# A change to a kernel

A Trainium2 kernel in raw Bass. Each change is traced through the code before it is run; then its result is given, and at the end why.

## The inputs

From the reference program:

~~~python
kernel_name = 'mk_decoder_preln_d2_seqx_r4_0a6ac5'
~~~

The reference program's inputs, by name, type and shape:

~~~text
x: float32 [8, 512, 256]
ctx_1024: float32 [8, 64, 256]
mask_BxSxS2_ff0: float32 [8, 512, 64]
L0_attn_w_attn: float32 [768, 256]
L0_attn_w_proj: float32 [256, 256]
L0_xattn_wq: float32 [256, 256]
L0_xattn_bq: float32 [256]
L0_xattn_wk: float32 [256, 256]
L0_xattn_bk: float32 [256]
L0_xattn_wv: float32 [256, 256]
L0_xattn_bv: float32 [256]
L0_xattn_wo: float32 [256, 256]
L0_xattn_bo: float32 [256]
L0_ffn_w_router: float32 [256]
L0_ffn_W_qkv: float32 [768, 256]
L0_ffn_W_out: float32 [256, 256]
L0_ffn_g1: float32 [256]
L0_ffn_g2: float32 [256]
L0_ffn_W1: float32 [682, 256]
L0_ffn_W2: float32 [682, 256]
L0_ffn_W3: float32 [256, 682]
L1_attn_qkv_w: float32 [768, 256]
L1_attn_proj_w: float32 [256, 256]
L1_attn_proj_b: float32 [256]
L1_attn_q_norm_w: float32 [16]
L1_attn_k_norm_w: float32 [16]
L1_xattn_WQ_w: float32 [256, 256]
L1_xattn_WQ_b: float32 [256]
L1_xattn_WK_w: float32 [256, 256]
L1_xattn_WK_b: float32 [256]
L1_xattn_WV_w: float32 [256, 256]
L1_xattn_WV_b: float32 [256]
L1_xattn_WO_w: float32 [256, 256]
L1_xattn_WO_b: float32 [256]
L1_ffn_w_up: float32 [8, 1024, 256]
L1_ffn_w_down: float32 [8, 256, 1024]
L1_ffn_b_up: float32 [8, 1024]
L1_ffn_b_down: float32 [8, 256]
L1_ffn_w_router: float32 [8, 256]
~~~

## The kernel

This version passes the check below. Parts that the changes do not touch are left out, as marked.

~~~python
from contextlib import ExitStack
import numpy as np
import concourse.bass as bass
from concourse import mybir
F32 = mybir.dt.float32
BF16 = mybir.dt.bfloat16
I32 = mybir.dt.int32
U32 = mybir.dt.uint32
ALU = mybir.AluOpType
ACT = mybir.ActivationFunctionType
AX = mybir.AxisListType.X
P = 128
B, S, D, H = 8, 512, 256, 16
HD = D // H
TT = S // P
KD = D // P
NG, GH = 4, 4
# ... lines 18 to 20 left out
KROWS = ROWS + 3
# ... lines 22 to 24 left out
def wait(eng, sem, value):
    if not isinstance(value, int) or value > 0:
        eng.wait_ge(sem, value)
def hold(eng, sem, value, passed):
    if not isinstance(value, int):
        eng.wait_ge(sem, value)
        eng.sem_inc(passed)
    elif value > 0:
        eng.wait_ge(sem, value)
def make_constants(nc, c):
    made = nc.alloc_semaphore("constants_made")
    with nc.Block() as block:
        @block.gpsimd
        def _(pool):
            pool.memset(c.ident[:], 0.0).then_inc(made, 1)
            pool.memset(c.causal_kq[:], 0.0).then_inc(made, 1)
# ... lines 41 to 49 stand in the diff
                               pattern=[[1, P]], channel_multiplier=-1).then_inc(made, 1)
            pool.affine_select(out=c.causal_qk[:], in_=c.causal_qk[:], compare_op=ALU.is_ge, fill=NEG, base=0,
                               pattern=[[-1, P]], channel_multiplier=1).then_inc(made, 1)
# ... lines 53 to 63 stand in the diff
    made = []
    def sem(what):
        s = nc.alloc_semaphore(f"{name}_{what}")
        made.append(s)
        return s
    with ExitStack() as ctx:
        def sb(what, shape, dt=F32):
            return ctx.enter_context(nc.sbuf_tensor(f"{name}_{what}", shape, dt))
        def ps(what, shape, dt=F32):
            return ctx.enter_context(nc.psum_tensor(f"{name}_{what}", shape, dt))
# ... lines 74 to 77 left out
        mean_var = sb("mean_var", [P, TT, 2])
        var_eps = sb("var_eps", [P, TT])
        rstd = sb("rstd", [P, TT])
        xn = sb("xn", [P, TT, D])
# ... lines 82 to 110 left out
        ready = sem("ready")
        pool_passed, dve_passed, sp_passed = sem("pool_passed"), sem("dve_passed"), sem("sp_passed")
        loaded = sem("loaded")
        x_loaded = [sem(f"x_loaded{b}") for b in range(B)] if x_in is not None else None
        scaled = sem("scaled")
        ln_stats, ln_aggr, ln_eps, ln_rstd, ln_done = (sem(s) for s in ("ln_stats", "ln_aggr", "ln_eps", "ln_rstd", "ln_done"))
        xt_full, xt_copied = sem("xt_full"), sem("xt_copied")
# ... lines 118 to 138 left out
        with nc.Block() as block:
            @block.sync
            def _(sp):
                def load_x(b):
                    sp.dma_start(c.x[:, b], x_in[b].rearrange("(t p) d -> p t d", p=P)).then_inc(x_loaded[b], 16)
# ... lines 144 to 154 left out
                def stack(b, g):
# ... lines 156 to 163 left out
                    rows = slice((g % 2) * 64, (g % 2) * 64 + 64)
                    for stk, item, which in ((q_stack, 2 * half, Q_PART), (k_stack, 2 * half + 1, K_PART)):
                        for r, part in enumerate(which):
                            sp.dma_start(stk[HD * r:HD * r + HD, GH * g:GH * g + GH, :],
                                         scratch[item, rows, part, :].rearrange("(h d) t -> d h t", d=HD)
                                         ).then_inc(stacked[g], 16)
                def place_shift(number, g):
                    hold(sp, shift_c, number, sp_passed)
                    for i in range(3):
                        sp.dma_start(q_stack[SHIFT + i:SHIFT + i + 1, GH * g:GH * g + GH, :],
                                     shift1[:, g % 2, i, :]).then_inc(shift_placed[g], 16)
                for g in range(NG):
# ... lines 176 to 183 stand in the diff
                        hold(sp, score_full, 64 * b + 16 * g + 16, sp_passed)
                        stack(b + 1, g)
# ... lines 186 to 193 stand in the diff
            def _(pool):
                pool.memset(values[:, :, :, HD:], 1.0).then_inc(ready, 1)
                pool.wait_ge(ready, 1)
                pool.memset(k_stack[SHIFT:KROWS], 1.0).then_inc(ready, 1)
                pool.wait_ge(ready, 2)
                if norm:
                    pool.memset(rms_eps[:], 1e-6).then_inc(ready, 1)
                pool.wait_ge(loaded, 16 * (5 if norm else 3))
                if norm:
                    pool.tensor_scalar(gains[:, 0:1], gains[:, 0:1], HD ** -0.5, None, ALU.mult).then_inc(scaled, 1)
                else:
                    pool.tensor_scalar(wqk[:, :, 0:D], wqk[:, :, 0:D], HD ** -0.5, None, ALU.mult).then_inc(scaled, 1)
                def layer_norm(b):
                    hold(pool, ln_aggr, 4 * b + 4, pool_passed)
                    pool.tensor_scalar(var_eps[:], mean_var[:, :, 1], 1e-5, None, ALU.add).then_inc(ln_eps, 1)
                    pool.wait_ge(ln_eps, b + 1)
                    pool.tensor_tensor(rstd[:], var_eps[:], c.minus_half[:, 0:TT], ALU.pow).then_inc(ln_rstd, 1)
                def square(b, i):
# ... lines 212 to 214 left out
                    pool.tensor_tensor(squares[:, i % 2], qk_raw[:, i], qk_raw[:, i], ALU.mult).then_inc(sq_done, 1)
# ... lines 216 to 218 left out
                def cut(b, i):
                    pool.wait_ge(part1_cut, 4 * b + i + 1)
                    pool.tensor_tensor(parts[:, i, 2], rest[:, i], parts[:, i, 1], ALU.subtract).then_inc(part2_cut, 1)
# ... lines 222 to 224 left out
                def shift(b, g):
# ... lines 226 to 229 left out
                    pool.tensor_tensor(shift1[:, g % 2, 2], shift_rest[:, g % 2], shift1[:, g % 2, 1],
                                       ALU.subtract).then_inc(shift_c, 1)
                def normalise(b, g):
                    pool.wait_ge(recip_done, 4 * b + g + 1)
                    wait(pool, e_full, 2 * b)
                    pool.tensor_tensor(o_norm[:, g], o_raw[:, g % 2], r_denom[:, g % 2], ALU.mult).then_inc(o_done, 1)
# ... lines 236 to 267 left out
            def _(act):
                act.preload_act_table_set("natural_log_exp_and_others")
                act.wait_ge(ready, 3 if norm else 2)
                def transposed(b):
                    for k in range(KD):
                        act.wait_ge(xt_full, 2 * b + k + 1)
# ... lines 274 to 364 left out
            def _(dve):
                def statistics(b):
# ... lines 367 to 371 left out
                    for t in range(TT):
# ... lines 373 to 376 left out
                        dve.bn_aggr(mean_var[:, t], stats[:, t]).then_inc(ln_aggr, 1)
                def layer_norm(b):
                    dve.wait_ge(ln_aggr, 4 * b + 4)
                    wait(dve, xt_full, 2 * b)
                    dve.wait_ge(ln_rstd, b + 1)
                    for t in range(TT):
                        dve.tensor_scalar(xn[:, t], xtile(b, t), mean_var[:, t, 0:1], rstd[:, t:t + 1],
                                          ALU.subtract, ALU.mult).then_inc(ln_done, 1)
# ... lines 385 to 432 left out
                def add(b):
                    for t in range(2):
                        dve.wait_ge(e_full, 2 * b + t + 1)
                        dst = c.x[:, b, 2 * t:2 * t + 2] if isinstance(b, int) else c.x[:, bass.ds(b, 1), 2 * t:2 * t + 2, :]
# ... lines 437 to 647 left out
def cross_attention(nc, c, name, w_q, w_k, w_v, w_o, bias_q, bias_k, bias_v, ctx_t, ctx_twice, mask_t=None):
    masked = mask_t is not None
    made = []
    S2 = ctx_t.shape[1] // B
    NP = H // 2
    def sem(what):
        s = nc.alloc_semaphore(f"{name}_{what}")
        made.append(s)
        return s
    with ExitStack() as ctx:
        def sb(what, shape, dt=F32):
            return ctx.enter_context(nc.sbuf_tensor(f"{name}_{what}", shape, dt))
        def ps(what, shape, dt=F32):
            return ctx.enter_context(nc.psum_tensor(f"{name}_{what}", shape, dt))
        wq, wk, wv = (sb(what, [P, KD, D]) for what in ("wq", "wk", "wv"))
        wo = sb("wo", [P, NG, D])
        bias = sb("bias", [P, 4])
# ... lines 665 to 668 left out
        mean_var = sb("mean_var", [P, TT, 2])
        var_eps = sb("var_eps", [P, TT])
        rstd = sb("rstd", [P, TT])
        xn = sb("xn", [P, TT, D])
# ... lines 673 to 696 left out
        ready, scaled = sem("ready"), sem("scaled")
        pool_passed, dve_passed, sp_passed = sem("pool_passed"), sem("dve_passed"), sem("sp_passed")
        loaded, ctx_loaded = sem("loaded"), sem("ctx_loaded")
        ln_stats, ln_aggr, ln_eps, ln_rstd, ln_done = (sem(s) for s in ("ln_stats", "ln_aggr", "ln_eps", "ln_rstd", "ln_done"))
        xt_full, xt_copied, qk_full = sem("xt_full"), sem("xt_copied"), sem("qk_full")
# ... lines 702 to 728 left out
        with nc.Block() as block:
            @block.sync
            def _(sp):
# ... lines 732 to 738 left out
                def load(b):
                    hold(sp, v_full, b, sp_passed)
                    src = ctx_twice[b] if isinstance(b, int) else ctx_twice[bass.ds(b, 1)].rearrange("o k p n -> (o k) p n")
# ... lines 742 to 816 left out
                def normalise(b, g):
                    pool.wait_ge(recip_done, 4 * b + g + 1)
                    wait(pool, e_full, 2 * b)
                    pool.tensor_tensor(o_norm[:, g], o_raw[:, g], r_denom[:, g], ALU.mult).then_inc(o_done, 1)
# ... lines 821 to 1125 left out
def mixture_of_depths(nc, c, w_router, w_qkv, w_o, gain1, gain2, w_1, w_2, w_3):
    made = []
    R = P
    SB = 2
    BS = B // SB
# ... lines 1131 to 1134 left out
    def sem(what):
        s = nc.alloc_semaphore(f"depths_{what}")
        made.append(s)
        return s
    with ExitStack() as ctx:
        def allocate(to):
            return (lambda what, shape, dt=F32: to.enter_context(nc.sbuf_tensor(f"depths_{what}", shape, dt)),
                    lambda what, shape, dt=F32: to.enter_context(nc.psum_tensor(f"depths_{what}", shape, dt)))
        sb, ps = allocate(ctx)
# ... lines 1144 to 1155 left out
        with ExitStack() as inner:
            sb1, ps1 = allocate(inner)
            router = sb1("router", [P, D])
            column = sb1("column", [P, P])
            before = sb1("before", [P, P])
            stats = sb1("stats", [P, TT, 6])
            mean_var = sb1("mean_var", [P, TT, 2])
            var_eps = sb1("var_eps", [P, TT])
            rstd = sb1("rstd", [P, TT])
# ... lines 1165 to 1176 left out
            ready, router_loaded = sem("ready"), sem("router_loaded")
            pool_passed, dve_passed = sem("pool_passed"), sem("dve_passed")
            ln_stats, ln_aggr, ln_eps, ln_rstd, ln_done = (sem(s) for s in ("ln_stats", "ln_aggr", "ln_eps", "ln_rstd", "ln_done"))
# ... lines 1180 to 1194 left out
            with nc.Block() as block:
# ... lines 1196 to 1207 left out
                def _(pool):
# ... lines 1209 to 1212 left out
                    pool.affine_select(out=before[:], in_=before[:], compare_op=ALU.is_gt, fill=0.0, base=0,
                                       pattern=[[-1, P]], channel_multiplier=1).then_inc(ready, 1)
# ... lines 1215 to 1239 left out
                def _(dve):
# ... lines 1241 to 1250 left out
                    def normalise(b, slot):
                        dve.wait_ge(ln_aggr, TT * b + TT)
                        wait(dve, chosen_full, b - 1)
                        wait(dve, h_added, b - 1)
                        dve.wait_ge(ln_rstd, b + 1)
                        for t in range(TT):
                            dve.tensor_scalar(h[:, slot, t], xtile(b, t), mean_var[:, t, 0:1], rstd[:, t:t + 1],
                                              ALU.subtract, ALU.mult).then_inc(ln_done, 1)
                        wait(dve, rows_full, b - 1)
                        wait(dve, counted, COUNTS * (b - 1))
                        wait(dve, scored, TT * b)
                        for t in range(TT):
                            dve.wait_ge(ln_done, TT * b + t + 1)
                            dve.scalar_tensor_tensor(product[:, t], h[:, slot, t], 1.0, router[:], ALU.mult, ALU.mult,
                                                     accum_out=score[:, slot, t:t + 1]).then_inc(scored, 1)
# ... lines 1266 to 1301 left out
                def _(pe):
                    def gather(b, slot):
                        pe.wait_ge(scored, TT * b + TT)
                        wait(pe, counted, COUNTS * (b - 1))
                        for t in range(TT):
                            last = pe.transpose(score_rows[:, slot, P * t:P * t + P], score[:, slot, t:t + 1].to_broadcast([P, P]), c.ident[:])
                        last.then_inc(rows_full, 1)
                        pe.wait_ge(picked, TT * b + TT)
                        wait(pe, back_copied, b - 1)
                        for t in range(TT):
                            last = pe.transpose(back_ps[:, slot, P * t:P * t + P], pick[:, slot, t], c.ident[:])
                        last.then_inc(back_full, 1)
                        wait(pe, sq_done, b - 1)
                        for t in range(TT):
                            last = pe.matmul(chosen_ps[:, slot, 0:D], pick[:, slot, t], h[:, slot, t], start=(t == 0), stop=(t == TT - 1))
                        last.then_inc(chosen_full, 1)
                    pairs(pe, gather)
        xT = sb("xT", [P, KD, S])
        rows = sb("rows", [P, BS, D])
# ... lines 1321 to 1337 left out
        constants, rms_done, rows_done, t_full, qk_full, v_full, v_copied = (
# ... lines 1339 to 1343 left out
        score_full, max_done, exp_done, sums_inverted, probs_scaled, turned, turned_copied = (
# ... lines 1345 to 1363 left out
        with nc.Block() as block:
# ... lines 1365 to 1461 left out
            def _(dve):
# ... lines 1463 to 1487 left out
                def attend(s):
                    for i in range(UNITS + 7):
# ... lines 1490 to 1499 left out
                        if 2 <= i <= UNITS + 1:
                            dve.wait_ge(turned, n - 1)
# ... lines 1502 to 1506 left out
                def feed_forward(s):
                    for f in range(FT):
# ... lines 1509 to 1511 left out
                        dve.tensor_tensor(gated[0:r, f], silu[0:r, f % 2], turned_ps[0:r, f % 2], ALU.mult).then_inc(gated_done, 1)
                    for i in range(BS + 1):
# ... lines 1514 to 1518 left out
                        if i >= 1:
                            q = BS * s + i - 1
                            for half in range(2):
                                dve.wait_ge(back_out, 2 * q + half + 1)
                                b = bank("back", s, 2 * (i - 1) + half)
                                dst = c.x[:, q, 2 * half:2 * half + 2]
                                dve.tensor_tensor(dst, general[:, b].rearrange("p (t d) -> p t d", t=2), dst, ALU.add).then_inc(general_read[b], 1)
# ... lines 1526 to 1539 left out
            def _(pe):
# ... lines 1541 to 1550 left out
                def turn(j):
                    pe.wait_ge(rows_done, BS * j + BS)
# ... lines 1553 to 1588 left out
                def turn_probs(n):
# ... lines 1590 to 1595 left out
                    last.then_inc(turned, 1)
# ... lines 1597 to 1666 left out
                attend(0)
                project(1)
                feed_forward(0)
                attend(1)
# ... lines 1671 to 1698 stand in the diff
        return s
    with ExitStack() as ctx:
        def sb(what, shape, dt=F32):
            return ctx.enter_context(nc.sbuf_tensor(f"experts_{what}", shape, dt))
        def ps(what, shape, dt=F32):
# ... lines 1704 to 1713 stand in the diff
        down_bias = sb("down_bias", [E, D])
        router = sb("router", [P, KD, E])
        stats = sb("stats", [P, NT, 6])
        mean_var = sb("mean_var", [P, NT, 2])
        var_eps = sb("var_eps", [P, NT])
        rstd = sb("rstd", [P, NT])
# ... lines 1720 to 1723 left out
        best, best2, place, place2, gap, odds, total, gate1, gate2 = (
            sb(what, [P, NT]) for what in ("best", "best2", "place", "place2", "gap", "odds", "total", "gate1", "gate2"))
        gates = sb("gates", [P, NT, E])
# ... lines 1727 to 1730 left out
        thresholds = sb("thresholds", [P, E, NT])
        filled_tiles = sb("filled_tiles", [P, E, NT])
        tiles = sb("tiles", [P, E])
        tile0 = sb("tile0", [P, E])
# ... lines 1735 to 1746 stand in the diff
        token_now = sb("token_now", [P, 2], U32)
        result = sb("result", [P, 2, D])
        up_ps = ps("up_ps", [P, 4, S])
        down_ps = ps("down_ps", [P, 2, S])
        turn_ps = ps("turn_ps", [P, 2, S])
        loaded, biases_loaded, weights_loaded = sem("loaded"), sem("biases_loaded"), sem("weights_loaded")
        ready, ln_stats, ln_aggr, ln_eps, ln_rstd, ln_done = (
            sem(s) for s in ("ready", "ln_stats", "ln_aggr", "ln_eps", "ln_rstd", "ln_done"))
# ... lines 1755 to 1761 stand in the diff
            sem(s) for s in ("bias_taken", "up_full", "gelu_done", "down_full", "weighted", "added"))
        sp_passed, dve_passed, pool_passed = sem("sp_passed"), sem("dve_passed"), sem("pool_passed")
        def tile_loop(eng, body):
            body(0, 0)
            body(1, 1)
            body(2, 0)
            with eng.Fori(1, (TILES - 3) // 2) as j:
                body(2 * j + 1, 1)
                body(2 * j + 2, 0)
        def expert_at(eng, i):
            cell = expert_of[0:1, i:i + 1] if isinstance(i, int) else expert_of[0:1, bass.ds(i, 1)]
            return eng.value_load(cell, min_val=0, max_val=E - 1)
# ... lines 1774 to 1780 stand in the diff
                sp.dma_start(router[:], w_router.rearrange("(k p) e -> p k e", p=P)).then_inc(loaded, 16)
                sp.dma_start(up_bias[:], b_up).then_inc(biases_loaded, 16)
# ... lines 1783 to 1807 stand in the diff
                for e in range(E):
                    pool.memset(count[:, :, e], float(e)).then_inc(ready, 1)
                pool.memset(ones[:], 1.0).then_inc(ready, 1)
                pool.memset(earlier[:], 1.0).then_inc(ready, 1)
# ... lines 1812 to 1836 stand in the diff
                    pool.indirect_dma_start(out=out.rearrange("b s d -> (b s) d"),
# ... lines 1838 to 1847 stand in the diff
                for b in range(B):
                    wait(act, logits_full, b - 1)
                    for k in range(KD):
                        act.wait_ge(xt_full, 2 * b + k + 1)
                        act.activation(xnT[:, b % 2, k], up_ps[:, (2 * b + k) % 4], ACT.Copy).then_inc(xt_copied, 1)
                act.wait_ge(logits_full, B)
# ... lines 1854 to 1859 stand in the diff
                act.preload_act_table_set("gelu_and_others")
                act.wait_ge(biases_loaded, 32)
                act.wait_ge(stored, 16 * B)
                act.wait_ge(routed, route_steps)
                def units(i, slot):
                    wait(act, gelu_done, UT * (i - 1))
                    act.activation(bias_now[:, slot], of(up_bias, expert_at(act, i)), ACT.Copy).then_inc(bias_taken, 1)
                    act.wait_ge(bias_taken, i + 1)
                    wait(act, down_full, i - 1)
                    for u in range(UT):
                        if u % 4 == 0:
                            act.wait_ge(up_full, 2 * i + u // 4 + 1)
                        act.activation(hidden[:, slot, u], up_ps[:, 2 * slot + u // 4, P * (u % 4):P * (u % 4) + P], ACT.Gelu,
                                       bias=bias_now[:, slot, u:u + 1]).then_inc(gelu_done, 1)
                tile_loop(act, units)
                units(TILES - 2, 1)
                units(TILES - 1, 0)
            @block.vector
            def _(dve):
                for b in range(B):
                    for t in range(TT):
                        dve.bn_stats(stats[:, TT * b + t], c.x[:, b, t]).then_inc(ln_stats, 1)
                for n in range(NT):
                    dve.wait_ge(ln_stats, n + 1)
# ... lines 1884 to 1897 stand in the diff
                def then(instruction):
                    nonlocal steps
                    steps += 1
                    instruction.then_inc(routed, 1)
                    dve.wait_ge(routed, steps)
                def pick(source, value, number, one_hot):
                    then(dve.tensor_reduce(value[:], source[:], AX, ALU.max))
                    then(dve.tensor_tensor(past[:], source[:], wide(value[:]), ALU.is_lt))
# ... lines 1906 to 1912 stand in the diff
                pick(logits, best2, place2, second)
                then(dve.tensor_tensor(gap[:], best2[:], best[:], ALU.subtract))
                assert steps == 12
                then(dve.tensor_tensor(chosen[:], first[:], second[:], ALU.add))
                dve.wait_ge(odds_done, 1)
                then(dve.tensor_scalar(total[:], odds[:], 1.0, None, ALU.add))
                then(dve.reciprocal(gate1[:], total[:]))
                then(dve.tensor_tensor(gate2[:], gate1[:], odds[:], ALU.mult))
                then(dve.tensor_tensor(gates[:], first[:], wide(gate1[:]), ALU.mult))
# ... lines 1922 to 1929 left out
                while span < NT:
                    then(dve.tensor_copy(running[:, 1 - at, 0:span], running[:, at, 0:span]))
                    then(dve.tensor_tensor(running[:, 1 - at, span:], running[:, at, span:], running[:, at, 0:NT - span], ALU.add))
                    at, span = 1 - at, 2 * span
                then(dve.tensor_tensor(position[:, 1:], position[:, 1:], running[:, at, 0:NT - 1], ALU.add))
                then(dve.tensor_tensor(filled_tiles[:], thresholds[:], running[:, at, NT - 1].unsqueeze(2).to_broadcast([P, E, NT]), ALU.is_lt))
                then(dve.tensor_reduce(tiles[:], filled_tiles[:], AX, ALU.add))
                for e in range(1, E):
                    then(dve.tensor_tensor(tile0[:, e:e + 1], tile0[:, e - 1:e], tiles[:, e - 1:e], ALU.add))
                then(dve.scalar_tensor_tensor(position[:], tile0[:].unsqueeze(1).to_broadcast([P, NT, E]), float(P), position[:], ALU.mult, ALU.add))
                for k, one_hot in enumerate((first, second)):
# ... lines 1941 to 1968 stand in the diff
                    dve.tensor_copy(tileT[:, slot], turn_ps[:, slot, 0:D].rearrange("p (k n) -> p k n", k=KD)).then_inc(turned_copied, 1)
                    e = expert_at(dve, i)
                    dve.tensor_copy(up_now[:, slot].rearrange("p k u -> p (k u)"), of(up, e)).then_inc(weights_copied, 1)
                def weigh(i, slot):
                    dve.wait_ge(down_full, i + 1)
                    dve.wait_ge(taken, 2 * i + 2)
                    wait(dve, added, 16 * (i - 1))
# ... lines 1976 to 1985 stand in the diff
                tile_loop(dve, tile)
                take(TILES - 1, 0)
                weigh(TILES - 2, 1)
                weigh(TILES - 1, 0)
            @block.tensor
            def _(pe):
                pe.wait_ge(loaded, 16)
                for b in range(B + 1):
                    if b < B:
                        pe.wait_ge(ln_done, TT * b + TT)
                        for k in range(KD):
# ... lines 1997 to 2000 left out
                            last.then_inc(xt_full, 1)
                    if b >= 1:
# ... lines 2003 to 2008 left out
                        last.then_inc(logits_full, 1)
# ... lines 2010 to 2012 left out
                pe.matmul(turn_ps[:, 0, 0:NT * E], ones[:], marks, start=True, stop=True).then_inc(ranks_full, 1)
                pe.wait_ge(routed, 19)
                for i in range(NT // 4):
                    wait(pe, gt_copied, i - 3)
                    for t in range(4):
                        last = pe.transpose(up_ps[0:E, i % 4, P * t:P * t + P], gates[:, 4 * i + t], c.ident[:])
# ... lines 2019 to 2032 stand in the diff
                    for k in range(KD):
                        last = pe.transpose(turn_ps[:, slot, P * k:P * k + P], tile_rows[:, slot, P * k:P * k + P], c.ident[:])
                    last.then_inc(turned, 1)
                def units(i, slot):
# ... lines 2037 to 2045 left out
                def output(i, slot):
                    e = expert_at(pe, i)
                    pe.wait_ge(gelu_done, UT * i + UT)
                    wait(pe, weighted, i - 1)
# ... lines 2050 to 2056 left out
                def tile(i, slot):
                    units(i + 1, 1 - slot)
                    turn(i + 2, slot)
                    output(i, slot)
# ... lines 2061 to 2064 left out
    nc.clear_and_free_semaphores(made)
    nc.all_engine_barrier()
class Shared:
    def __init__(self, nc, ctx):
        def sb(name, shape, dt=F32):
            return ctx.enter_context(nc.sbuf_tensor(name, shape, dt))
        self.x = sb("x_stream", [P, B, TT, D])
        self.ident = sb("ident", [P, P])
        self.ident_b = sb("ident_b", [P, P], BF16)
        self.causal_kq = sb("causal_kq", [P, P], BF16)
# ... lines 2075 to 2081 stand in the diff
        rows = np.zeros((NG, GH, 32, D), np.float32)
        rows[:, :, :HD] = w.reshape(NG, GH, HD, D)
        if bias is not None:
            rows[0, 0, HD] = bias
        return rows.reshape(NG, P, D)
# ... lines 2087 to 2117 left out
                    i["mask_t"] if masked else None)
STAGES = {
    "1": lambda nc, c, i: self_attention(nc, c, "self0", i["l0_qk"], i["l0_v"], i["l0_o"], True, x_in=i["x"]),
    "2": lambda nc, c, i: cross_stage(nc, c, "x0", i, False),
# ... lines 2122 to 2128 stand in the diff
        c = Shared(nc, ctx)
        constants_made = make_constants(nc, c)
        nc.clear_and_free_semaphores(constants_made)
        nc.all_engine_barrier()
# ... lines 2133 to 2147 left out
~~~

## The check

Each version is built for the chip and then run in the instruction-level simulator with its race detector on. The run must end, and the outputs must be finite and agree with the reference within bounds. A version can fail by a data race, a semaphore race, a deadlock, NaN or inf, wrong values, a read of memory that it has not written, or a refusal by the build. The simulator fills memory that was never written with NaN and refuses most reads of bytes that still belong to an earlier tile.

## Change 1, to the kernel above

~~~diff
--- before.py
+++ after.py
@@ -41,9 +41,7 @@
             pool.memset(c.causal_qk[:], 0.0).then_inc(made, 1)
             pool.memset(c.head_ones[:], 1.0).then_inc(made, 1)
             pool.memset(c.minus_half[:], -0.5).then_inc(made, 1)
-            pool.memset(c.slots.filling[:], 0.0).then_inc(made, 1)
-            pool.wait_ge(made, 6)
-            pool.memset(c.slots.filling[:, Slots.ID:Slots.ID + 1].bitcast(U32), Slots.NOBODY).then_inc(made, 1)
+            pool.wait_ge(made, 5)
             pool.affine_select(out=c.ident[:], in_=c.ident[:], compare_op=ALU.not_equal, fill=1.0, base=0,
                                pattern=[[-1, P]], channel_multiplier=1).then_inc(made, 1)
             pool.affine_select(out=c.causal_kq[:], in_=c.causal_kq[:], compare_op=ALU.is_ge, fill=NEG, base=0,
@@ -53,11 +51,11 @@
             view = c.head_ones[:].rearrange("p (h d) -> p h d", d=HD)
             pool.affine_select(out=view, in_=view, compare_op=ALU.is_ge, fill=0.0, base=0,
                                pattern=[[-HD, P // HD], [0, HD]], channel_multiplier=1).then_inc(made, 1)
-            pool.wait_ge(made, 11)
+            pool.wait_ge(made, 9)
             pool.affine_select(out=view, in_=view, compare_op=ALU.is_ge, fill=0.0, base=HD - 1,
                                pattern=[[HD, P // HD], [0, HD]], channel_multiplier=-1).then_inc(made, 1)
             pool.tensor_copy(c.ident_b[:], c.ident[:]).then_inc(made, 1)
-            pool.wait_ge(made, 13)
+            pool.wait_ge(made, 11)
     return [made]
 def self_attention(nc, c, name, w_qk, w_v, w_o, causal, norm_weights=None, x_in=None):
     norm = norm_weights is not None
@@ -176,8 +174,6 @@
                     stack(0, g)
                 place_shift(1, 0)
                 def sequence(b):
-                    if x_in is not None:
-                        c.slots.fill(sp, b)
                     for g in range(NG):
                         for group in ((1, 2), (), (3,), (4,))[g]:
                             place_shift(4 * b + group + 1, group % NG)
@@ -186,8 +182,6 @@
                 sequence(0)
                 with sp.Fori(1, B - 1) as b:
                     sequence(b)
-                if x_in is not None:
-                    c.slots.fill(sp, B - 1)
                 for g in (1, 2, 3):
                     place_shift(4 * (B - 1) + g + 1, g)
             @block.gpsimd
@@ -1671,28 +1665,15 @@
                 feed_forward(1)
     nc.clear_and_free_semaphores(made)
     nc.all_engine_barrier()
-class Slots:
-    E = 8
-    TILES = 2 * B * S // P + E - 1
-    FILLED = B * -(-TILES // B)
-    ID, GATES = D, D + 1
-    ROW = D + 1 + E
-    NOBODY = 1 << 20
-    def __init__(self, nc, ctx):
-        self.dram = nc.dram_tensor("expert_rows_dram", [self.FILLED, P, self.ROW], F32).ap()
-        self.filling = ctx.enter_context(nc.sbuf_tensor("filling", [P, self.ROW], F32))
-        self.filled = nc.alloc_semaphore("slots_filled")
-    def fill(self, sp, b):
-        n = self.FILLED // B
-        dst = self.dram[n * b:n * b + n] if isinstance(b, int) else self.dram[bass.ds(n * b, n)]
-        sp.dma_start(dst.rearrange("n p d -> p n d"), self.filling[:].unsqueeze(1).to_broadcast([P, n, self.ROW])).then_inc(self.filled, 16)
-def mixture_of_experts(nc, c, slots, w_router, w_up, b_up, w_down, b_down, out):
+def mixture_of_experts(nc, c, w_router, w_up, b_up, w_down, b_down, out):
     made = []
     E = w_up.shape[0]
     U = w_up.shape[2]
     UT = U // P
     NT = B * TT
-    TILES, ROW, ID, GATES = slots.TILES, slots.ROW, slots.ID, slots.GATES
+    TILES = 2 * B * S // P + E - 1
+    TABLE = TILES + 1
+    NOBODY = float(1 << 20)
     def sem(what):
         s = nc.alloc_semaphore(f"moe_{what}")
         made.append(s)
@@ -1704,10 +1685,10 @@
             return ctx.enter_context(nc.psum_tensor(f"experts_{what}", shape, dt))
         up = sb("up", [P, E, KD * U])
         down = sb("down", [P, E, UT * D])
-        ROUTING = 4
+        ROUTING = 6
         xn = down[:, 7].rearrange("p (s t d) -> p s t d", s=2, d=D)
         xnT = down[:, 6].rearrange("p (s k n) -> p s k n", s=2, n=S)
-        gatesT = down[0:E, 4:6].rearrange("e o (n p) -> e (o n) p", p=P)
+        gatesT = down[0:E, 6:8].rearrange("e o (n p) -> e (o n) p", p=P)
         up_now = c.x[:, 0:4].rearrange("p (s b) t d -> p s (b t d)", s=2).rearrange("p s (k u) -> p s k u", k=KD)
         hidden = c.x[:, 4:6].rearrange("p s t d -> p s (t d)").rearrange("p s (u n) -> p s u n", n=P)
         up_bias = sb("up_bias", [P, E, UT])
@@ -1735,12 +1716,22 @@
         position = sb("position", [P, NT, E])
         where = sb("where", [P, 2, NT])
         slot_of = sb("slot_of", [P, 2, NT], U32)
-        tile_number = sb("tile_number", [P, TILES])
-        expert = sb("expert", [P, 2, TILES])
-        expert_of = sb("expert_of", [P, TILES], U32)
-        numbers = sb("numbers", [P, NT], U32)
-        rows = sb("rows", [P, 2, TT, ROW])
-        tile_rows = sb("tile_rows", [P, 2, ROW])
+        slot_tile, slot_row = sb("slot_tile", [P, 2, NT], U32), sb("slot_row", [P, 2, NT], U32)
+        tile_of, row_of = sb("tile_of", [P, 2, NT]), sb("row_of", [P, 2, NT])
+        tile_number = sb("tile_number", [P, TABLE])
+        row_number = sb("row_number", [P, P])
+        expert = sb("expert", [P, 2, TABLE])
+        expert_of = sb("expert_of", [P, TABLE], U32)
+        numbers = sb("numbers", [P, NT])
+        row_hot = sb("row_hot", [P, 4, P])
+        tile_hot = sb("tile_hot", [P, 4, 2, TABLE])
+        table = sb("table", [P, 2, TABLE])
+        vacant = sb("vacant", [P, TABLE])
+        source, target = sb("source", [P, TABLE]), sb("target", [P, TABLE])
+        source_row, target_row = sb("source_row", [P, TABLE], U32), sb("target_row", [P, TABLE], U32)
+        rows = nc.dram_tensor("expert_rows_dram", [B * S, D], F32).ap()
+        tile_rows = sb("tile_rows", [P, 2, D])
+        source_now = sb("source_now", [P, 2], U32)
         tileT = sb("tileT", [P, 2, KD, P])
         bias_now = sb("bias_now", [P, 2, UT])
         gate_now = sb("gate_now", [P, 2])
@@ -1755,7 +1746,8 @@
         xt_full, xt_copied, logits_full, logits_copied = (sem(s) for s in ("xt_full", "xt_copied", "logits_full", "logits_copied"))
         routed, odds_done, ranks_full, gt_full, gt_copied = (sem(s) for s in ("routed", "odds_done", "ranks_full", "gt_full", "gt_copied"))
         bias_full, bias_added = sem("bias_full"), sem("bias_added")
-        rows_done, scattered, stored = sem("rows_done"), [sem(f"scattered{i}") for i in range(2)], sem("stored")
+        rows_stored, stored = [sem(f"rows_stored{i}") for i in range(2)], sem("stored")
+        hot, table_full, located = sem("hot"), sem("table_full"), sem("located")
         rows_in = [sem(f"rows_in{i}") for i in range(2)]
         turned, turned_copied, weights_copied, taken = (sem(s) for s in ("turned", "turned_copied", "weights_copied", "taken"))
         bias_taken, up_full, gelu_done, down_full, weighted, added = (
@@ -1774,7 +1766,7 @@
         def of(tensor, e):
             return tensor[:, bass.ds(e, 1)].rearrange("p o n -> p (o n)")
         assert TILES % 2 == 1
-        route_steps = 55
+        route_steps = 59
         with nc.Block() as block:
             @block.sync
             def _(sp):
@@ -1783,25 +1775,16 @@
                 sp.dma_start(down_bias[:], b_down).then_inc(biases_loaded, 16)
                 for e in range(E):
                     sp.dma_start(up[:, e].rearrange("p (k u) -> p k u", k=KD), w_up[e].rearrange("(k p) u -> p k u", p=P)).then_inc(weights_loaded, 16)
+                for b in range(B):
+                    sp.wait_ge(ln_done, TT * b + TT)
+                    sp.dma_start(rows[S * b:S * b + S].rearrange("(t p) d -> p t d", p=P), xn[:, b % 2]).then_inc(rows_stored[b % 2], 16)
                 for e in range(E):
                     if e == ROUTING:
                         sp.wait_ge(bias_full, NT // 2)
-                        sp.wait_ge(gt_copied, NT // 4)
-                        sp.wait_ge(logits_full, 1)
                     sp.dma_start(down[:, e].rearrange("p (u d) -> p u d", d=D), w_down[e].rearrange("(u p) d -> p u d", p=P)).then_inc(weights_loaded, 16)
                 for b in range(B):
                     sp.wait_ge(bias_added, 2 * b + 2)
                     sp.dma_start(out[b].rearrange("(t p) d -> p t d", p=P), c.x[:, b]).then_inc(stored, 16)
-                sp.wait_ge(scattered[0], 16 * NT)
-                sp.wait_ge(scattered[1], 16 * NT)
-                def fetch(i, slot):
-                    hold(sp, turned, i - 1, sp_passed)
-                    hold(sp, taken, 2 * (i - 1), sp_passed)
-                    src = slots.dram[i] if isinstance(i, int) else slots.dram[bass.ds(i, 1)].rearrange("o p d -> (o p) d")
-                    sp.dma_start(tile_rows[:, slot], src).then_inc(rows_in[slot], 16)
-                tile_loop(sp, fetch)
-                fetch(TILES - 2, 1)
-                fetch(TILES - 1, 0)
                 sp.wait_ge(stored, 16 * B)
             @block.gpsimd
             def _(pool):
@@ -1812,25 +1795,24 @@
                 pool.memset(tile0[:], 0.0).then_inc(ready, 1)
                 pool.memset(expert[:], 0.0).then_inc(ready, 1)
                 pool.iota(thresholds[:], pattern=[[0, E], [P, NT]], base=0, channel_multiplier=0, allow_small_or_imprecise_dtypes=True).then_inc(ready, 1)
-                pool.iota(tile_number[:], pattern=[[1, TILES]], base=0, channel_multiplier=0, allow_small_or_imprecise_dtypes=True).then_inc(ready, 1)
-                pool.iota(numbers[:], pattern=[[P, NT]], base=0, channel_multiplier=1).then_inc(ready, 1)
-                pool.wait_ge(ready, E + 7)
+                pool.iota(tile_number[:], pattern=[[1, TABLE]], base=0, channel_multiplier=0, allow_small_or_imprecise_dtypes=True).then_inc(ready, 1)
+                pool.iota(numbers[:], pattern=[[P, NT]], base=1, channel_multiplier=1, allow_small_or_imprecise_dtypes=True).then_inc(ready, 1)
+                pool.iota(row_number[:], pattern=[[1, P]], base=0, channel_multiplier=0, allow_small_or_imprecise_dtypes=True).then_inc(ready, 1)
+                pool.wait_ge(ready, E + 8)
                 pool.affine_select(out=earlier[:], in_=earlier[:], compare_op=ALU.is_gt, fill=0.0, base=0,
                                    pattern=[[1, P]], channel_multiplier=-1).then_inc(ready, 1)
                 pool.wait_ge(ln_aggr, NT)
                 pool.tensor_scalar(var_eps[:], mean_var[:, :, 1], 1e-5, None, ALU.add).then_inc(ln_eps, 1)
                 pool.wait_ge(ln_eps, 1)
                 pool.tensor_tensor(rstd[:], var_eps[:], c.minus_half[:, 0:NT], ALU.pow).then_inc(ln_rstd, 1)
-                pool.wait_ge(slots.filled, 16 * B)
-                for b in range(B):
-                    pool.wait_ge(rows_done, (TT + 2) * (b + 1))
-                    for t in range(TT):
-                        for k in range(2):
-                            pool.indirect_dma_start(
-                                out=slots.dram.rearrange("n p d -> (n p) d"),
-                                out_offset=bass.IndirectOffsetOnAxis(ap=slot_of[:, k, TT * b + t:TT * b + t + 1], axis=0),
-                                in_=rows[:, b % 2, t], in_offset=None).then_inc(scattered[b % 2], 16)
-                pool.wait_ge(stored, 16 * B)
+                for i in range(2):
+                    pool.wait_ge(rows_stored[i], 16 * B // 2)
+                def gather(i, slot):
+                    hold(pool, located, i + 1, pool_passed)
+                    hold(pool, turned, i - 1, pool_passed)
+                    pool.indirect_dma_start(out=tile_rows[:, slot], out_offset=None, in_=rows,
+                                            in_offset=bass.IndirectOffsetOnAxis(ap=source_now[:, slot:slot + 1], axis=0)
+                                            ).then_inc(rows_in[slot], 16)
                 def accumulate(i, slot):
                     hold(pool, weighted, i + 1, pool_passed)
                     hold(pool, added, 16 * i, pool_passed)
@@ -1838,10 +1820,17 @@
                                             out_offset=bass.IndirectOffsetOnAxis(ap=token_now[:, slot:slot + 1], axis=0),
                                             in_=result[:, slot], in_offset=None, bounds_check=B * S - 1, oob_is_err=False,
                                             compute_op=ALU.add).then_inc(added, 16)
-                tile_loop(pool, accumulate)
+                for i in range(3):
+                    gather(i, i % 2)
+                pool.wait_ge(stored, 16 * B)
+                def tile(i, slot):
+                    gather(i + 3, 1 - slot)
+                    accumulate(i, slot)
+                tile_loop(pool, tile)
                 accumulate(TILES - 2, 1)
                 accumulate(TILES - 1, 0)
                 pool.wait_ge(added, 16 * TILES)
+                pool.wait_ge(rows_in[TILES % 2], 16 * ((TILES + 2) // 2))
             @block.scalar
             def _(act):
                 act.preload_act_table_set("natural_log_exp_and_others")
@@ -1854,6 +1843,8 @@
                 act.activation(logits[:].rearrange("p n e -> p (n e)"), down_ps[:, 0, 0:NT * E], ACT.Copy).then_inc(logits_copied, 1)
                 act.wait_ge(routed, 12)
                 act.activation(odds[:], gap[:], ACT.Exp).then_inc(odds_done, 1)
+                for i in range(2):
+                    act.wait_ge(rows_stored[i], 16 * B // 2)
                 for i in range(NT // 4):
                     act.wait_ge(gt_full, i + 1)
                     act.activation(gatesT[:, 4 * i:4 * i + 4].rearrange("e n p -> e (n p)"), up_ps[0:E, i % 4], ACT.Copy).then_inc(gt_copied, 1)
@@ -1884,14 +1875,13 @@
                     dve.bn_aggr(mean_var[:, n], stats[:, n]).then_inc(ln_aggr, 1)
                 dve.wait_ge(ln_rstd, 1)
                 dve.wait_ge(ln_aggr, NT)
-                def normalise(to, b, done):
+                for b in range(B):
+                    wait(dve, xt_full, 2 * (b - 1))
+                    wait(dve, rows_stored[b % 2], 16 * (b // 2))
                     for t in range(TT):
                         n = TT * b + t
-                        dve.tensor_scalar(to[:, b % 2, t, 0:D], c.x[:, b, t], mean_var[:, n, 0:1], rstd[:, n:n + 1],
-                                          ALU.subtract, ALU.mult).then_inc(done, 1)
-                for b in range(B):
-                    wait(dve, xt_full, 2 * (b - 1))
-                    normalise(xn, b, ln_done)
+                        dve.tensor_scalar(xn[:, b % 2, t], c.x[:, b, t], mean_var[:, n, 0:1], rstd[:, n:n + 1],
+                                          ALU.subtract, ALU.mult).then_inc(ln_done, 1)
                 def wide(a):
                     return a.unsqueeze(2).to_broadcast([P, NT, E])
                 steps = 0
@@ -1906,7 +1896,7 @@
                     then(dve.scalar_tensor_tensor(past[:], past[:], float(E), count[:], ALU.mult, ALU.add))
                     then(dve.tensor_reduce(number[:], past[:], AX, ALU.min))
                     then(dve.tensor_tensor(one_hot[:], count[:], wide(number[:]), ALU.is_equal))
-                dve.wait_ge(ready, E + 8)
+                dve.wait_ge(ready, E + 9)
                 dve.wait_ge(logits_copied, 1)
                 pick(logits, best, place, first)
                 then(dve.scalar_tensor_tensor(logits[:], first[:], NEG, logits[:], ALU.mult, ALU.add))
@@ -1941,28 +1931,44 @@
                     then(dve.tensor_tensor(one_hot[:], one_hot[:], position[:], ALU.mult))
                     then(dve.tensor_reduce(where[:, k], one_hot[:], AX, ALU.add))
                 then(dve.tensor_copy(slot_of[:], where[:]))
-                for b in range(B):
-                    wait(dve, scattered[b % 2], 16 * 2 * TT * (b // 2))
-                    normalise(rows, b, rows_done)
-                    dve.tensor_copy(rows[:, b % 2, :, ID:ID + 1].bitcast(U32).rearrange("p t o -> p (t o)"), numbers[:, TT * b:TT * b + TT]).then_inc(rows_done, 1)
-                    dve.tensor_copy(rows[:, b % 2, :, GATES:], gates[:, TT * b:TT * b + TT]).then_inc(rows_done, 1)
-                    if b == 0:
-                        for e in range(1, E):
-                            then(dve.scalar_tensor_tensor(expert[:, e % 2], tile_number[:], tile0[:, e:e + 1], expert[:, (e - 1) % 2], ALU.is_ge, ALU.add))
-                        then(dve.tensor_copy(expert_of[:], expert[:, (E - 1) % 2]))
-                        assert steps == route_steps, steps
-                    for i in (2 * b, 2 * b + 1):
-                        dve.wait_ge(bias_full, i + 1)
-                        dve.wait_ge(rows_done, (TT + 2) * (b + 1))
-                        dst = c.x[:, b, 2 * (i % 2):2 * (i % 2) + 2]
-                        dve.tensor_tensor(dst, up_ps[:, i % 4].rearrange("p (t d) -> p t d", t=2), dst, ALU.add).then_inc(bias_added, 1)
+                then(dve.tensor_scalar(slot_tile[:], slot_of[:], 7, None, ALU.logical_shift_right))
+                then(dve.tensor_scalar(slot_row[:], slot_of[:], P - 1, None, ALU.bitwise_and))
+                then(dve.tensor_copy(tile_of[:], slot_tile[:]))
+                then(dve.tensor_copy(row_of[:], slot_row[:]))
+                for e in range(1, E):
+                    then(dve.scalar_tensor_tensor(expert[:, e % 2], tile_number[:], tile0[:, e:e + 1], expert[:, (e - 1) % 2], ALU.is_ge, ALU.add))
+                then(dve.tensor_copy(expert_of[:], expert[:, (E - 1) % 2]))
+                assert steps == route_steps, steps
+                def bias(i):
+                    dve.wait_ge(bias_full, i + 1)
+                    dst = c.x[:, i // 2, 2 * (i % 2):2 * (i % 2) + 2]
+                    dve.tensor_tensor(dst, up_ps[:, i % 4].rearrange("p (t d) -> p t d", t=2), dst, ALU.add).then_inc(bias_added, 1)
+                for m in range(2 * NT):
+                    n, k = m // 2, m % 2
+                    wait(dve, table_full, m - 3)
+                    dve.tensor_scalar(row_hot[:, m % 4], row_number[:], row_of[:, k, n:n + 1], None, ALU.is_equal).then_inc(hot, 1)
+                    for v, value in enumerate((numbers, (gate1, gate2)[k])):
+                        dve.tensor_scalar(tile_hot[:, m % 4, v], tile_number[:], tile_of[:, k, n:n + 1], value[:, n:n + 1],
+                                          ALU.is_equal, ALU.mult).then_inc(hot, 1)
+                    if m % 4 == 3:
+                        bias(m // 4)
+                dve.wait_ge(table_full, 2 * NT)
+                then(dve.tensor_copy(table[:].rearrange("p v n -> p (v n)"), turn_ps[:, 1, 0:2 * TABLE]))
+                then(dve.tensor_scalar(source[:], table[:, 0], -1.0, 0.0, ALU.add, ALU.max))
+                then(dve.tensor_scalar(vacant[:], table[:, 0], 0.0, NOBODY, ALU.is_equal, ALU.mult))
+                then(dve.scalar_tensor_tensor(target[:], table[:, 0], -1.0, vacant[:], ALU.add, ALU.add))
+                then(dve.tensor_copy(source_row[:], source[:]))
+                then(dve.tensor_copy(target_row[:], target[:]))
+                def locate(i, slot):
+                    hold(dve, rows_in[slot], 8 * (i - slot), dve_passed)
+                    cell = source_row[:, i:i + 1] if isinstance(i, int) else source_row[:, bass.ds(i, 1)]
+                    dve.tensor_copy(source_now[:, slot:slot + 1], cell).then_inc(located, 1)
                 def take(i, slot):
-                    e = expert_at(dve, i)
-                    dve.wait_ge(rows_in[slot], 8 * (i - slot) + 16)
-                    wait(dve, weighted, i - 1)
-                    wait(dve, added, 16 * (i - 1))
-                    dve.tensor_copy(token_now[:, slot:slot + 1], tile_rows[:, slot, ID:ID + 1].bitcast(U32)).then_inc(taken, 1)
-                    dve.tensor_copy(gate_now[:, slot:slot + 1], tile_rows[:, slot, bass.ds(e + GATES, 1)]).then_inc(taken, 1)
+                    hold(dve, weighted, i - 1, dve_passed)
+                    hold(dve, added, 16 * (i - 1), dve_passed)
+                    column = slice(i, i + 1) if isinstance(i, int) else bass.ds(i, 1)
+                    dve.tensor_copy(token_now[:, slot:slot + 1], target_row[:, column]).then_inc(taken, 1)
+                    dve.tensor_copy(gate_now[:, slot:slot + 1], table[:, 1, column]).then_inc(taken, 1)
                 def prepare(i, slot):
                     dve.wait_ge(turned, i + 1)
                     wait(dve, up_full, 2 * (i - 1))
@@ -1976,10 +1982,14 @@
                     dve.tensor_scalar(result[:, slot], down_ps[:, slot, 0:D], gate_now[:, slot:slot + 1], None, ALU.mult).then_inc(weighted, 1)
                 dve.wait_ge(stored, 16 * B)
                 dve.wait_ge(weights_loaded, 16 * 2 * E)
+                locate(0, 0)
+                locate(1, 1)
                 take(0, 0)
                 prepare(0, 0)
                 prepare(1, 1)
+                locate(2, 0)
                 def tile(i, slot):
+                    locate(i + 3, 1 - slot)
                     take(i + 1, 1 - slot)
                     prepare(i + 2, slot)
                     weigh(i, slot)
@@ -2019,14 +2029,20 @@
                     last.then_inc(gt_full, 1)
                 pe.wait_ge(gt_copied, NT // 4)
                 pe.wait_ge(biases_loaded, 32)
-                for i in range(NT // 2):
-                    wait(pe, bias_added, i - 3)
-                    for t in range(2):
-                        last = pe.matmul(up_ps[:, i % 4, D * t:D * t + D], gatesT[:, 2 * i + t], down_bias[:], start=True, stop=True)
-                    last.then_inc(bias_full, 1)
+                for m in range(2 * NT):
+                    pe.wait_ge(hot, 3 * m + 3)
+                    pe.matmul(turn_ps[:, 1, 0:2 * TABLE], row_hot[:, m % 4], tile_hot[:, m % 4].rearrange("p v n -> p (v n)"),
+                              start=(m == 0), stop=(m == 2 * NT - 1)).then_inc(table_full, 1)
+                    if m % 4 == 0:
+                        i = m // 4
+                        wait(pe, bias_added, i - 3)
+                        for t in range(2):
+                            last = pe.matmul(up_ps[:, i % 4, D * t:D * t + D], gatesT[:, 2 * i + t], down_bias[:], start=True, stop=True)
+                        last.then_inc(bias_full, 1)
                 pe.wait_ge(bias_added, NT // 2)
                 pe.wait_ge(routed, route_steps)
                 pe.wait_ge(weights_loaded, 16 * 2 * E)
+                pe.wait_ge(located, 1)
                 def turn(i, slot):
                     pe.wait_ge(rows_in[slot], 8 * (i - slot) + 16)
                     wait(pe, turned_copied, i - 1)
@@ -2075,7 +2091,6 @@
         self.causal_qk = sb("causal_qk", [P, P], BF16)
         self.head_ones = sb("head_ones", [P, P])
         self.minus_half = sb("minus_half", [P, 32])
-        self.slots = Slots(nc, ctx)
 def lay_out(**a):
     a = {k: np.asarray(v) for k, v in a.items()}
     def out_rows(w, bias=None):
@@ -2122,7 +2137,7 @@
     "3": lambda nc, c, i: mixture_of_depths(nc, c, *(i["mod_" + w] for w in ("router", "qkv", "o", "g1", "g2", "w1", "w2", "w3"))),
     "4": lambda nc, c, i: self_attention(nc, c, "self1", i["l1_qk"], i["l1_v"], i["l1_o"], False, norm_weights=(i["l1_qg"], i["l1_kg"])),
     "5": lambda nc, c, i: cross_stage(nc, c, "x1", i, True),
-    "6": lambda nc, c, i: mixture_of_experts(nc, c, c.slots, i["moe_router"], i["moe_up"], i["moe_bu"], i["moe_down"], i["moe_bd"], i["out"]),
+    "6": lambda nc, c, i: mixture_of_experts(nc, c, i["moe_router"], i["moe_up"], i["moe_bu"], i["moe_down"], i["moe_bd"], i["out"]),
 }
 def program(nc, i):
     with ExitStack() as ctx:
~~~

### Trace

**Step 1. Hunks in order.**
- `make_constants`: drops the two `filling` memsets; waits 6, 11, 13 become 5, 9, 11.
- `self_attention`: drops both `c.slots.fill` calls.
- `Slots`: removed. TILES = 64 + 7 = 71 and TABLE = 72 are now local.
- `gatesT` moves from `down[4:6]` to `down[6:8]`; ROUTING becomes 6.
- New SBUF: slot splits, `row_number`, `row_hot`, `tile_hot`, `table`, `vacant`, `source`/`target`, `source_now`. `rows` becomes DRAM [4096, 256].
- Semaphores `rows_stored`, `hot`, `table_full`, `located` are added; `rows_done` and `scattered` go.
- SP stores xn to `rows` and loses `fetch`.
- Pool: one more iota, `gather` added, scatter removed.
- ACT waits for `rows_stored` before writing gatesT.
- DVE: the table build, `locate`, and a new `take`.
- PE: 64 table matmuls into `turn_ps[:, 1]`, interleaved with the bias matmuls, then a wait on `located`.

**Step 2. Constants.** The memsets are ident, causal_kq, causal_qk, head_ones and minus_half, so `made` reaches 5. Three affine_selects and the first one on `view` give 9. The second on `view` and the `ident_b` copy give 11. All three waits are exact totals. The removed fills only incremented `slots.filled`, whose one waiter in Pool is removed too.

**Step 3. Ready counts.** The old total E+7 before the affine gains `row_number`, giving E+8, and the affine makes E+9. DVE waits for `E + 9`. Lines 2010 to 2012 are left out, but the printed PE use of `hot` comes after DVE passed that wait.

**Step 4. Space.** Added per partition: 1024 (four slot splits) + 512 + 2048 + 2304 + 576 + 1440 + 8, plus 16 for wider tables, about 7.9 KB. Removed: 8480 for `rows`, 72 from `tile_rows`, 1060 for `filling`. Usage shrinks.

**Step 5. Is xn stored before it is overwritten?** SP waits `ln_done` at 4b+4, then reads `xn[:, b % 2]`. At b=2 DVE waits `rows_stored[0]` at 16, so store 0 has landed; at b=7 it waits `rows_stored[1]` at 48, stores 1, 3, 5. Store b+2 cannot be issued until DVE has passed that wait, so two stores never share one semaphore in flight. Four stores per semaphore give 64 = `16 * B // 2`.

**Step 6. Does the moved gatesT collide with xn and xnT?** It lies on partitions 0 to 7 of slices 6 and 7, which hold xnT and xn. ACT has waited `logits_full` at B, so PE is done with xnT and with xn before it. ACT now also waits both `rows_stored`, which ends the SP reads. UT·D is 2048 by the 4096-element view, and 4096 = NT·P fits two slices. SP writes down[6] and down[7] only after `bias_full` 16, the last matmul reading gatesT; that chain includes `gt_copied` and every logits matmul. The two dropped SP waits are therefore implied. Slices 0 to 5 have no alias now.

**Step 7. Route steps.** Shift, and, copy, copy add four to 55. The expert chain moves but keeps its eight steps, so the assertion sees 59. Six later `then` calls carry `routed` to 65; the waits at 59 remain thresholds for the expert table.

**Step 8. Are the integer operations legal?** `slot_of` and both outputs are U32 in SBUF on VectorE. The Trainium skill (DVE scalar operands page) makes logical shifts and AND exact on raw 32-bit lanes, with immediates as raw patterns. The Python ints 7 and 127 must be encoded as integers; the printed lines do not show the builder doing that. Slots stay below 71·128 = 9088, so conversions to fp32 are exact.

**Step 9. Table pipeline.** For m=0, DVE makes one `row_hot` and two `tile_hot` writes, `hot` = 3, and PE waits 3. At m=4 DVE waits `table_full` 1 before reusing buffer 0. At m=63 PE waits 192 and DVE had waited 60. Bias: PE issues i=0 at m=0, DVE consumes it at m=3. At m=16, i=4 waits `bias_added` 1, already produced at m=3. At m=60, i=15 waits 12; bias(11) came at m=47. No cycle appears, and both sides make 16.

**Step 10. PSUM.** 2·72 = 144 fp32 columns fit a bank. Only m=0 has `start`, and interleaved bias matmuls start in `up_ps` banks. The Trainium skill (PSUM page) says `first_mm` clears only its own bank and quadrants, so the open table sum survives. DVE reads it after `table_full` 64. PE's later `turn(1, 1)` into the same bank follows `located` 1, which follows the waited table copy. No simultaneous bank access remains.

**Step 11. Table values.** `numbers` is 128n + p + 1, the row index of `(t p)` plus one. The product puts it at [row, tile]. Both pointer scalars are fp32 [P,1]. An empty cell holds 0: source = max(-1, 0) = 0, a written row; target = -1 + 1048576 = 1048575, beyond 4095 and skipped. Its gate is 0. Column 71 is written too, as zeros, so no unwritten value enters gather 71.

**Step 12. Gather slots.** Gather 0 and 1 need `located` 1 and 2. Locate(2,0) waits `rows_in[0]` 16, so gather 0 has consumed `source_now[0]`. Gather 2 waits `turned` 1, so tile 0 has left `tile_rows[0]`. PE turn(2) waits 32. In the middle, locate(33,1) waits 256 = 16·16, gathers 1 through 31; gather 33 waits `turned` 32. Last, tile(68,0) runs locate(71,1), waiting 560 = 35·16, and gather(71,1), waiting `turned` 70. Index 71 is inside TABLE. Pool's final wait 16·36 = 576 covers the 36 odd gathers. Even gather 70 is covered by PE's turn(70).

**Step 13. Is there a cycle among Pool, DVE and PE?** DVE's prepare(0) and prepare(1) need turned 1 and 2, which need only gathers 0 and 1. Pool issues gather 2, waits `stored`, then gather 3 needs located 4 (first in DVE tile 0) and turned 2. Accumulate 0 needs weighted 1: DVE take(1), prepare(2) with turned 3 from gather 2, then weigh(0). In tile 1, locate(4) needs gather 2, take(2) needs added 16, from Pool's tile 0. Pool's gather 4 needs located 5 and turned 3. Progress continues in the same pattern.

**Step 14. Token and gate buffers.** take(i) holds `weighted` i-1 and `added` 16(i-1), so weigh(i-2) and accumulate(i-2) are finished with the slot. weigh waits `taken` 2i+2. The initial c.x bias write is ordered against old normalise reads through ln_done, PE, logits and routed. Output accumulation still follows `stored` 128, and consecutive accumulates wait `added` 16i.

**Step 15. Weighing.** No fault was found. The riskiest new access is the gather into `tile_rows` through a reused `source_now`, closed by `hold(dve, rows_in[slot], 8 * (i - slot), dve_passed)` and `hold(pool, turned, i - 1, pool_passed)`. Residual doubt lies in the integer immediates and in left-out PE lines. The forecast is a pass.

Verdict before the run: it passes the check (chance of passing: 84 in 100).

### Result

The version passed the check.

## Why change 1 passed

A near version failed with a data race:

~~~text
RaceCondition: Single-core race (core 0)
WRITE(experts_down) without proper synchronization with prior op READ(experts_down) that updates moe_rows_stored0 to 64, but this WRITE only waited on moe_rows_stored0 >= 48 since its last clear or decrement (72 increments before that are not counted). The prior op is SDMA packets on HWDGE queue of SP (qSPDynamicHW) engines 0,1,2,3,4,5,6,7,8,9,10,11,12,13,14,15 (#1474 on engine 0).
[cut]
~~~

From that version to this one:

~~~diff
--- before.py
+++ after.py
@@ -1844,4 +1844,6 @@
                 act.wait_ge(routed, 12)
                 act.activation(odds[:], gap[:], ACT.Exp).then_inc(odds_done, 1)
+                for i in range(2):
+                    act.wait_ge(rows_stored[i], 16 * B // 2)
                 for i in range(NT // 4):
                     act.wait_ge(gt_full, i + 1)
~~~

The weakest place is the moved `gatesT`, now `down[0:E, 6:8]`, which overlays `xn` in `down[:, 7]`. SP stores `xn` to DRAM. Those stores read SBUF asynchronously, and PE's last use of `xn` does not prove that they have finished.

DVE's last waits are 48 on each `rows_stored` semaphore, at b=6 and b=7. Through PE and `logits_full`, ACT inherits only 48, so stores 6 and 7 may still be reading. ACT's copies for i=4 and 5 write xn slot 0, and those for i=6 and 7 write slot 1. The loop `act.wait_ge(rows_stored[i], 16 * B // 2)` raises both to 64. SP's later load of `down[7]` is covered too, through `gt_copied` and `bias_full`.

The near version differs only in lacking this loop. Its message reports a READ of `experts_down` that brings `moe_rows_stored0` to 64 against a WRITE that waited only for 48. That read is store b=6. The writer is not named; ACT's gatesT copy is likely.

The deciding rule, from the message and the DMA page, is that a DMA has finished with its bytes only at its full semaphore count.

The trace in hindsight. The forecast was right. Step 6 decided it: "ACT now also waits both `rows_stored`, which ends the SP reads". Step 5 supplied the counts, 48 at b=7 and 64 in all. Step 15 ranked the `source_now` gather as riskiest and did not name the store-against-gatesT overlap there, though step 6 had closed it. The integer immediates of step 8 were an open doubt; the pass settles them for the build and the simulator only. Step 3 touched left-out lines 2010 to 2012, and step 15 kept a doubt about unseen PE lines; the pass shows no fault there in the simulator. A chip was not run.

To carry over. When a scratch view is moved onto a buffer that a new DMA also reads, check that the new writer waits for the final full count of that DMA's semaphore, because waits made for double-buffer reuse leave each slot's last transfer uncovered.
